# A change to a kernel

A Trainium2 kernel in raw Bass. Each change is traced through the code before it is run; then its result is given, and at the end why.

## The inputs

From the reference program:

~~~python
kernel_name = 'mk_xattn_ffn_d1_seqx_r8_f7d4ae'
~~~

The reference program's inputs, by name, type and shape:

~~~text
x: float32 [64, 128, 128]
ctx_1024: float32 [64, 120, 128]
fside_1x1xSxS2_0: float32 [1, 1, 128, 120]
L0_xattn_Wq: float32 [1024, 128]
L0_xattn_Wk: float32 [1024, 128]
L0_xattn_Wv: float32 [1024, 128]
L0_xattn_Wp: float32 [128, 1024]
L0_ffn_gate_w: float32 [8, 128]
L0_ffn_w_gate: float32 [8, 512, 128]
L0_ffn_w_up: float32 [8, 512, 128]
L0_ffn_w_down: float32 [8, 128, 512]
~~~

## The kernel

This version passes the check below. Parts that the changes do not touch are left out, as marked.

~~~python
from contextlib import ExitStack
import concourse.bass as bass
from concourse import mybir
ALU = mybir.AluOpType
ACT = mybir.ActivationFunctionType
AX = mybir.AxisListType.X
F32 = mybir.dt.float32
F16 = mybir.dt.float16
U32 = mybir.dt.uint32
EPS = 1e-5
WSCALE = 16.0
FRONT = 5
DRAIN = 4
PV_LAG = 4
SPLIT_LAG = PV_LAG + 1
PROJ_LAG = PV_LAG + 4
X1_GROUP = (PROJ_LAG + 3) % 4
def cross_attention_moe_kernel(nc, x, ctx_t, bias, wqkv_t, wp_t, gate_t, ffn_w, out):
    S, B, D = x.shape
    K = ctx_t.shape[2]
    HD = wqkv_t.shape[1] // 3
    PAIRS = wp_t.shape[1]
    H = 2 * PAIRS
    DH = HD // H
    GROUPS = 4
    GH = H // GROUPS
    GP = PAIRS // GROUPS
    E = gate_t.shape[1]
    I = ffn_w.shape[1] // (3 * E)
    CAP = S // E * 2
    WCH = ffn_w.shape[1] // B
    SCORE = float(D) ** -0.5 / (WSCALE * WSCALE)
    assert S == 128 and D == 128 and DH == 64 and B % 16 == 0 and CAP == 32
    QK = GP * (S + K)
    OW = DH + 1
    with ExitStack() as ctx:
        def sb(name, shape, dt):
            return ctx.enter_context(nc.sbuf_tensor(name, shape, dt))
        def sem(name):
            return ctx.enter_context(nc.semaphore(name))
        x_sb = sb("x_sb", [S, B, D], F32)
        xg_hi = sb("xg_hi", [S, B, D], F16)
        xg_lo = sb("xg_lo", [S, B, D], F16)
        ffn_hi = sb("ffn_hi", [D, 3 * E * I], F16)
        ffn_lo = sb("ffn_lo", [D, 3 * E * I], F16)
# ... lines 46 to 54 left out
def attention(nc, v):
    x, ctx_t, bias, wqkv_t, wp_t, gate_t, ffn_w = (v[n] for n in (
        "x", "ctx_t", "bias", "wqkv_t", "wp_t", "gate_t", "ffn_w"))
    S, B, D, K, HD, H, DH, E = (v[n] for n in ("S", "B", "D", "K", "HD", "H", "DH", "E"))
    PAIRS, GROUPS, GH, GP, WCH, SCORE, QK, OW = (v[n] for n in (
        "PAIRS", "GROUPS", "GH", "GP", "WCH", "SCORE", "QK", "OW"))
    x_sb, xg_hi, xg_lo, ffn_hi, ffn_lo, logits, ident, ident_h, iota, gate_sb = (v[n] for n in (
        "x_sb", "xg_hi", "xg_lo", "ffn_hi", "ffn_lo", "logits", "ident", "ident_h", "iota", "gate_sb"))
    with ExitStack() as ctx:
        def sb(name, shape, dt):
            return ctx.enter_context(nc.sbuf_tensor(name, shape, dt))
        def two(name, shape, dt):
            return [sb(f"{name}{i}", shape, dt) for i in range(2)]
        def bank(name):
            return ctx.enter_context(nc.psum_tensor(name, [128, 512], F32))
        sem = v["sem"]
        w_hi = sb("w_hi", [D, 3 * HD], F16)
        w_lo = sb("w_lo", [D, 3 * HD], F16)
        wp_sb = sb("wp_sb", [2 * DH, PAIRS, D], F32)
        wp_hi = sb("wp_hi", [2 * DH, PAIRS, D], F16)
        wp_lo = sb("wp_lo", [2 * DH, PAIRS, D], F16)
        bias_sb = sb("bias_sb", [S, K], F32)
        half = sb("half", [128, 2], F32)
        ctx_f = two("ctx_f", [D, K], F32)
        ctx_hi = two("ctx_hi", [D, K], F16)
        ctx_lo = two("ctx_lo", [D, K], F16)
        wst = two("wst", [D, WCH], F32)
        wsc = sb("wsc", [D, WCH], F32)
        stats = sb("stats", [S, 2, 6], F32)
        mv = sb("mv", [S, 2, 2], F32)
        vpe = sb("vpe", [S, 2], F32)
        rstd = sb("rstd", [S, 2], F32)
        xn = sb("xn", [S, D], F32)
        xn_hi = sb("xn_hi", [S, D], F16)
        xn_lo = sb("xn_lo", [S, D], F16)
        xn2 = sb("xn2", [S, D], F32)
        xT = two("xT", [D, 2, S], F16)
        x2T = sb("x2T", [D, S], F32)
# ... lines 93 to 98 left out
        BLOCKS = 2 * GH + 2 * GP
# ... lines 100 to 114 left out
        loaded_wv, loaded_wq, loaded_wk = sem("loaded_wv"), sem("loaded_wq"), sem("loaded_wk")
        loaded_b, loaded_xc, loaded_ffn = sem("loaded_b"), sem("loaded_xc"), sem("loaded_ffn")
        weight_parts = ((loaded_wv, slice(2 * HD, 3 * HD)), (loaded_wq, slice(0, HD)), (loaded_wk, slice(HD, 2 * HD)))
        const_ready = sem("const_ready")
        ident_h_ready = sem("ident_h_ready")
        w_hi_ready, w_ready = sem("w_hi_ready"), sem("w_ready")
        bias_ready = sem("bias_ready")
        ctx_ready, ffnw_ready = sem("ctx_ready"), sem("ffnw_ready")
        pool_chain = sem("pool_chain")
        x_stats_ready, x1_stats_ready, rsum_ready = sem("x_stats_ready"), sem("x1_stats_ready"), sem("rsum_ready")
        stats_ready, rstd_ready = sem("stats_ready"), sem("rstd_ready")
        xn_ready, xn2_ready = sem("xn_ready"), sem("xn2_ready")
        xg_ready = sem("xg_ready")
        xT_written, x2T_written = sem("xT_written"), sem("x2T_written")
        xn_parts_ready, xT_ready, x2T_ready = sem("xn_parts_ready"), sem("xT_ready"), sem("x2T_ready")
# ... lines 130 to 142 left out
        def live(b):
            return not isinstance(b, int) or 0 <= b < B
        def upto(count):
            return min(count, B) if isinstance(count, int) else count
        def some(count):
            return not isinstance(count, int) or count > 0
        def alone(eng):
            eng.nop(nofuse=True)
        def slots(eng, slot, end=last, loop_end=loop_end, first=first):
            for t in range(first, FRONT):
                slot(t, t % 2)
            with eng.Fori(FRONT, loop_end - 1, 2) as t:
                slot(t, FRONT % 2)
                slot(t + 1, (FRONT + 1) % 2)
            for t in range(loop_end, end):
                slot(t, t % 2)
        def behind(t, g, k):
            return t - 1 + (g - k) // GROUPS, (g - k) % GROUPS
        block = ctx.enter_context(nc.Block())
        @block.sync
        def _(sp):
            def load_x(b, par):
                if some(b):
                    sp.wait_ge(loaded_xc, 32 * b)
                    alone(sp)
                sp.dma_start(x_sb[:, b, :], x[:, b, :]).then_inc(loaded_xc, 16)
                if some(b - 1):
                    sp.wait_ge(ctx_ready, b - 1)
                    alone(sp)
                sp.dma_start(ctx_f[par][:, :], ctx_t[:, b, :]).then_inc(loaded_xc, 16)
            def load_ffn(b, par):
                if some(b):
                    sp.wait_ge(loaded_ffn, 16 * b)
                if some(b - 1):
                    sp.wait_ge(ffnw_ready, b - 1)
                alone(sp)
                src = ffn_w[:, bass.ds(b * WCH, WCH)] if not isinstance(b, int) else ffn_w[:, b * WCH:(b + 1) * WCH]
                sp.dma_start(wst[par][:, :], src).then_inc(loaded_ffn, 16)
            def turn(t, g):
                n = 4 * (t - 1) + g
                b5, g5 = behind(t, g, PV_LAG)
                blocks = slice(0 if live(t - 1) else 2 * GH, BLOCKS)
                if not live(t - 1) and not live(b5):
                    return
                if live(t - 1):
                    sp.wait_ge(p_lo_ready, n + 1)
                    alone(sp)
                    if some(n - GROUPS + 1):
                        sp.wait_ge(pv_written, n - GROUPS + 1)
                    alone(sp)
                if live(b5):
                    sp.wait_ge(o_lo_ready, 4 * b5 + g5 + 1)
                    alone(sp)
                    if some(4 * b5 + g5 - GROUPS + 1):
                        sp.wait_ge(proj_written, 4 * b5 + g5 - GROUPS + 1)
                    alone(sp)
                sp.dma_start_transpose(turned[g][:, blocks, :], parts[g][:, blocks, :].rearrange("p a b -> p (a b)")
                                       ).then_inc(moved[g], 16)
            def slot(t, par):
                for g in range(GROUPS):
                    turn(t, g)
                    if g == 0 and live(t + 2):
                        load_x(t + 2, par)
                    if g == 1 and live(t + 1):
                        load_ffn(t + 1, (par + 1) % 2)
            load_x(0, 0)
            slots(sp, slot, end=B + 3, loop_end=loop_end - 2)
        @block.gpsimd
        def _(pool):
            pool.memset(ident[:, :], 0.0).then_inc(pool_chain, 1)
            pool.memset(half[:, :], -0.5).then_inc(const_ready, 1)
            pool.memset(vpe[:, :], 1.0).then_inc(const_ready, 1)
            pool.memset(mv[:, :, :], 1.0).then_inc(const_ready, 1)
            for i in range(2):
                pool.memset(v_hi[i][:, :, DH:OW], 1.0).then_inc(const_ready, 1)
            for i in range(GROUPS):
                pool.memset(parts[i][:, :, :], 0.0).then_inc(const_ready, 1)
            pool.wait_ge(pool_chain, 1)
            pool.affine_select(out=ident[:, :], in_=ident[:, :], compare_op=ALU.not_equal, fill=1.0,
                               base=0, pattern=[[-1, 128]], channel_multiplier=1).then_inc(const_ready, 1)
            pool.iota(iota[:, :], pattern=[[1, 128]], base=0, channel_multiplier=0,
                      allow_small_or_imprecise_dtypes=True).then_inc(const_ready, 1)
            pool.wait_ge(const_ready, 11)
            pool.tensor_copy(ident_h[:, :], ident[:, :]).then_inc(ident_h_ready, 1)
            def upper_parts(t, g):
                if live(t - 1):
                    n = 4 * (t - 1) + g
                    pool.wait_ge(probs_ready, n + 1)
                    if some(t - 1):
                        pool.wait_ge(moved[g], 16 * (t - 1))
                    alone(pool)
                    pool.tensor_copy(p_parts[g][:, 0, :, 0:K], probs[g % 2][:, :, :]).then_inc(p_hi_ready, 1)
            def lower_o(t, g):
                b5, g5 = behind(t, g, SPLIT_LAG)
                if live(b5):
                    n = 4 * b5 + g5
                    pool.wait_ge(o_hi_ready, n + 1)
                    pool.tensor_tensor(o_parts[g5][:, 1, :, :], o_sb[g5 % 2][:, :, :], o_parts[g5][:, 0, :, :],
                                       ALU.subtract).then_inc(o_lo_ready, 1)
            def slot(t, par):
                c = chain(t)
                at = slice(t * WCH, (t + 1) * WCH) if isinstance(t, int) else bass.ds(t * WCH, WCH)
                i = (par + 1) % 2
                lower_o(t, 0)
                pool.wait_ge(stats_ready, t + 2)
                alone(pool)
                pool.tensor_scalar(vpe[:, :], mv[:, :, 1], EPS, None, ALU.add).then_inc(pool_chain, 1)
                pool.wait_ge(pool_chain, c[0])
                if some(upto(t + 1)):
                    pool.wait_ge(xn_ready, upto(t + 1))
                if some(t - 4):
                    pool.wait_ge(xn2_ready, t - 4)
                pool.tensor_tensor(rstd[:, :], vpe[:, :], half[:, :], ALU.pow).then_inc(rstd_ready, 1)
                if live(t + 1):
                    pool.wait_ge(loaded_xc, (t + 2) * 32)
                    if some(4 * t):
                        pool.wait_ge(v_written, 4 * t)
                    alone(pool)
                    pool.tensor_copy(ctx_hi[i][:, :], ctx_f[i][:, :]).then_inc(pool_chain, 1)
                if live(t):
                    if some(t):
                        pool.wait_ge(ffnw_ready, t)
                    pool.wait_ge(loaded_ffn, (t + 1) * 16)
                    alone(pool)
                    pool.tensor_scalar(wsc[:, :], wst[par][:, :], WSCALE, None, ALU.mult).then_inc(pool_chain, 1)
                upper_parts(t, 0)
                lower_o(t, 1)
                if live(t + 1):
                    pool.wait_ge(pool_chain, c[1])
                    pool.tensor_tensor(ctx_lo[i][:, :], ctx_f[i][:, :], ctx_hi[i][:, :],
                                       ALU.subtract).then_inc(ctx_ready, 1)
                    pool.wait_ge(xn_ready, t + 2)
                    if some(t + 1):
                        pool.wait_ge(xT_written, t + 1)
                    alone(pool)
                    pool.tensor_copy(xn_hi[:, :], xn[:, :]).then_inc(pool_chain, 1)
                    pool.wait_ge(pool_chain, c[3])
                    pool.tensor_tensor(xn_lo[:, :], xn[:, :], xn_hi[:, :], ALU.subtract).then_inc(xn_parts_ready, 1)
                upper_parts(t, 1)
                lower_o(t, 2)
                if live(t):
                    pool.wait_ge(pool_chain, c[2])
                    alone(pool)
                    pool.tensor_copy(ffn_hi[:, at], wsc[:, :]).then_inc(pool_chain, 1)
                if live(t - 4):
                    pool.wait_ge(xn2_ready, t - 3)
                    alone(pool)
                    pool.tensor_copy(xg_hi[:, t - 4, :], xn2[:, :]).then_inc(pool_chain, 1)
                upper_parts(t, 2)
                lower_o(t, 3)
                if live(t):
                    pool.wait_ge(pool_chain, c[4])
                    pool.tensor_tensor(ffn_lo[:, at], wsc[:, :], ffn_hi[:, at], ALU.subtract).then_inc(ffnw_ready, 1)
                if live(t - 4):
                    pool.wait_ge(pool_chain, c[5])
                    pool.tensor_tensor(xg_lo[:, t - 4, :], xn2[:, :], xg_hi[:, t - 4, :],
                                       ALU.subtract).then_inc(xg_ready, 1)
                upper_parts(t, 3)
            def chain(t):
                def before(lag, each):
                    return each * (t - lag) if not isinstance(t, int) else each * min(max(t - lag, 0), B)
                c = 1 + (t + 1) + before(-1, 2) + before(0, 2) + before(4, 1)
                out = [c + 1]
                for batch in (t + 1, t, t + 1, t, t - 4):
                    out.append(out[-1] + (1 if live(batch) else 0))
                return out
            slots(pool, slot)
        @block.scalar
        def _(act):
            for loaded_part, at in weight_parts:
                act.dma_start(w_f[:, at], wqkv_t[:, at]).then_inc(loaded_part, 16)
            act.dma_start(bias_sb[:, :], bias).then_inc(loaded_b, 16)
            act.dma_start(wp_sb[:, :, :], wp_t).then_inc(loaded_b, 16)
            act.dma_start(gate_sb[:, :], gate_t).then_inc(loaded_b, 16)
            for loaded_part, at in weight_parts:
                act.wait_ge(loaded_part, 16)
                nc.scalar.activation(w_hi[:, at], w_f[:, at], ACT.Copy, scale=WSCALE).then_inc(w_hi_ready, 1)
            def step(t, par, g):
                n = 4 * (t - 1) + g
                tw, gw, pw = (t, g - 1, par) if g else (t - 1, GROUPS - 1, (par + 1) % 2)
                if isinstance(t, int) and t == 0 and g == 0:
                    act.wait_ge(loaded_b, 48)
                    nc.scalar.activation(wp_hi[:, :, :].rearrange("p a b -> p (a b)"),
                                         wp_sb[:, :, :].rearrange("p a b -> p (a b)"), ACT.Copy,
                                         scale=WSCALE).then_inc(wp_hi_ready, 1)
                if live(tw):
                    act.wait_ge(v_written, 4 * tw + gw + 1)
                    if some(4 * (tw - 2) + gw + 1):
                        act.wait_ge(pv_written, 4 * (tw - 2) + gw + 1)
                    nc.scalar.copy(v_hi[pw][0:K, GH * gw:GH * (gw + 1), 0:DH],
                                   bk_b[gw % 2][0:K, 0:GH * DH].rearrange("p (a b) -> p a b", a=GH)).then_inc(v_hi_ready, 1)
                    act.wait_ge(qk_written, 4 * tw + gw + 1)
                    if some(4 * (tw - 2) + gw + 1):
                        act.wait_ge(scores_written, 4 * (tw - 2) + gw + 1)
                    nc.scalar.copy(qk[pw][:, gw, :], bk_a[:, 0:QK]).then_inc(qk_ready, 1)
                b5, g5 = behind(t, g, SPLIT_LAG)
                if live(b5):
                    act.wait_ge(o_ready, 4 * b5 + g5 + 1)
                    if some(b5 + 1):
                        act.wait_ge(moved[g5], 16 * (b5 + 1))
                    alone(act)
                    nc.scalar.copy(o_parts[g5][:, 0, :, :], o_sb[g5 % 2][:, :, :]).then_inc(o_hi_ready, 1)
                if gw == 2:
                    if live(tw - 4):
                        act.wait_ge(x2T_written, tw - 3)
                    if live(tw + 1):
                        act.wait_ge(xT_written, tw + 2)
                        if some(4 * tw):
                            act.wait_ge(qk_written, 4 * tw)
                        nc.scalar.copy(xT[(pw + 1) % 2][:, :, :].rearrange("p a b -> p (a b)"),
                                       xn_turned).then_inc(xT_ready, 1)
                    if live(tw - 4):
                        if some(tw - 4):
                            act.wait_ge(logits_written, tw - 4)
                        nc.scalar.copy(x2T[:, :], x2_turned).then_inc(x2T_ready, 1)
                if gw == GROUPS - 1 and live(tw - 4):
                    act.wait_ge(logits_written, tw - 3)
                    nc.scalar.copy(logits[:, tw - 4, :], gate_out).then_inc(logits_ready, 1)
                if live(t - 1):
                    act.wait_ge(neg_ready, n + 1)
                    if some(n - 1):
                        act.wait_ge(p_lo_ready, n - 1)
                    for i in range(GH):
                        e = nc.scalar.activation(probs[g % 2][:, i, :], neg[g % 2][:, i, :], ACT.Exp,
                                                 bias=negmax[g % 2][:, i:i + 1], scale=-1.0)
                    e.then_inc(probs_ready, 1)
            slots(act, lambda t, par: [step(t, par, g) for g in range(GROUPS)])
            step(last, last % 2, 0)
        @block.vector
        def _(dve):
            dve.wait_ge(const_ready, 11)
            def step(t, par, g):
                n = 4 * (t - 1) + g
                tw, gw, pw = (t, g - 1, par) if g else (t - 1, GROUPS - 1, (par + 1) % 2)
                if g == 0 and live(t + 1):
                    dve.wait_ge(loaded_xc, (t + 2) * 32)
                    if some(t + 1):
                        dve.wait_ge(stats_ready, t + 1)
                    alone(dve)
                    nc.vector.bn_stats(stats[:, 0, :], x_sb[:, t + 1, :]).then_inc(x_stats_ready, 1)
                if live(t - 1):
# ... lines 384 to 393 left out
                if g == 0:
                    if live(t + 1):
                        dve.wait_ge(x_stats_ready, t + 2)
                    if live(t - 4):
                        dve.wait_ge(x1_stats_ready, t - 3)
                        if some(t - 4):
                            dve.wait_ge(xn2_ready, t - 4)
                    if some(t + 1):
                        dve.wait_ge(rstd_ready, t + 1)
                    alone(dve)
                    for k in [k for k, b in ((0, t + 1), (1, t - 4)) if live(b)]:
                        a = nc.vector.bn_aggr(mv[:, k, :], stats[:, k, :])
                    a.then_inc(stats_ready, 1)
                if g == 1 and live(t + 1):
                    dve.wait_ge(rstd_ready, t + 2)
                    if some(t + 1):
                        dve.wait_ge(xn_parts_ready, t + 1)
                    nc.vector.tensor_scalar(xn[:, :], x_sb[:, t + 1, :], mv[:, 0, 0:1], rstd[:, 0:1],
                                            ALU.subtract, ALU.mult).then_inc(xn_ready, 1)
                if g == X1_GROUP and live(t - 3):
                    dve.wait_ge(proj_written, 4 * (t - 3) + 4)
                    nc.vector.scalar_tensor_tensor(
                        out=x_sb[:, t - 3, :], in0=bk_y[:, 0:D], scalar=1.0 / (WSCALE * WSCALE),
                        in1=x_sb[:, t - 3, :], op0=ALU.mult, op1=ALU.add).then_inc(x1_ready, 1)
                b4, g4 = behind(t, g, PV_LAG)
                o = bk_o[:, 0:GH * OW].rearrange("p (a b) -> p a b", a=GH)
# ... lines 420 to 424 left out
                if live(tw):
                    dve.wait_ge(v_hi_ready, 4 * tw + gw + 1)
                    at = slice(GH * gw, GH * (gw + 1))
                    nc.vector.tensor_tensor(v_lo[pw][0:K, at, :],
                                            bk_b[gw % 2][0:K, 0:GH * DH].rearrange("p (a b) -> p a b", a=GH),
                                            v_hi[pw][0:K, at, 0:DH], ALU.subtract).then_inc(v_lo_ready, 1)
                if live(b4):
                    dve.wait_ge(rsum_ready, 4 * b4 + g4 + 1)
                    if some(4 * b4 + g4 - 1):
                        dve.wait_ge(o_lo_ready, 4 * b4 + g4 - 1)
                    nc.vector.tensor_tensor(o_sb[g4 % 2][:, :, :], o[:, :, 0:DH],
                                            rsum[:, :].rearrange("p (a b) -> p a b", b=1).to_broadcast([S, GH, DH]),
                                            ALU.mult).then_inc(o_ready, 1)
                if g == X1_GROUP and live(t - 3):
                    dve.wait_ge(x1_ready, t - 2)
                    alone(dve)
                    nc.vector.bn_stats(stats[:, 1, :], x_sb[:, t - 3, :]).then_inc(x1_stats_ready, 1)
                if g == 1 and live(t - 4):
                    dve.wait_ge(rstd_ready, t + 2)
                    if some(t - 4):
                        dve.wait_ge(x2T_written, t - 4)
                    if some(t - 4):
                        dve.wait_ge(xg_ready, t - 4)
                    nc.vector.tensor_scalar(xn2[:, :], x_sb[:, t - 4, :], mv[:, 1, 0:1], rstd[:, 1:2],
                                            ALU.subtract, ALU.mult).then_inc(xn2_ready, 1)
                b1, g1 = behind(t, g, 1)
                if live(b1):
                    dve.wait_ge(p_hi_ready, 4 * b1 + g1 + 1)
                    nc.vector.tensor_tensor(p_parts[g1][:, 1, :, 0:K], probs[g1 % 2][:, :, :],
                                            p_parts[g1][:, 0, :, 0:K], ALU.subtract).then_inc(p_lo_ready, 1)
                if isinstance(t, int) and t == 1 and g == 0:
                    dve.wait_ge(wp_hi_ready, 1)
                    nc.vector.scalar_tensor_tensor(out=wp_lo[:, :, :], in0=wp_sb[:, :, :], scalar=WSCALE,
                                                   in1=wp_hi[:, :, :], op0=ALU.mult, op1=ALU.subtract).then_inc(wp_ready, 1)
            def slot(t, par):
                for g in range(GROUPS):
                    step(t, par, g)
            slot(first, first % 2)
            for i in range(3):
                at = weight_parts[i][1]
                dve.wait_ge(w_hi_ready, i + 1)
                nc.vector.scalar_tensor_tensor(out=w_lo[:, at], in0=w_f[:, at], scalar=WSCALE, in1=w_hi[:, at],
                                               op0=ALU.mult, op1=ALU.subtract).then_inc(w_ready, 1)
            dve.wait_ge(loaded_b, 48)
            nc.vector.tensor_scalar(bias_sb[:, :], bias_sb[:, :], 1.0 / SCORE, None,
                                    ALU.mult).then_inc(bias_ready, 1)
            dve.wait_ge(bias_ready, 1)
            slots(dve, slot, first=first + 1)
        @block.tensor
        def _(pe):
            pe.wait_ge(const_ready, 11)
            pe.wait_ge(ident_h_ready, 1)
            def product(out, lhs, rhs, **kw):
                (lh, ll), (rh, rl) = lhs, rhs
                nc.tensor.matmul(out, lh, rh, start=True, stop=False)
                nc.tensor.matmul(out, ll, rh, start=False, stop=False)
                return nc.tensor.matmul(out, lh, rl, start=False, stop=True)
            def step(t, par, g):
                n = 4 * (t - 1) + g
# ... lines 484 to 550 left out
                if g == 2:
# ... lines 552 to 555 left out
                    if live(t - 4):
                        if some(t - 4):
                            pe.wait_ge(x2T_ready, t - 4)
                        pe.wait_ge(xn2_ready, t - 3)
                        nc.tensor.transpose(x2_turned, xn2[:, :], ident[:, :]).then_inc(x2T_written, 1)
                    if live(t + 1):
                        pe.wait_ge(xn_parts_ready, t + 2)
# ... lines 563 to 571 left out
def routing(nc, v, scratch, bk_aff, bk_idx):
    S, B, E, CAP = (v[n] for n in ("S", "B", "E", "CAP"))
    logits, ident, pick, gain, sem = (v[n] for n in ("logits", "ident", "pick", "gain", "sem"))
    R = B // 16
    used = [0]
    def part(*shape):
        size = 1
        for n in shape:
            size *= n
        used[0] += size
        names = "abcd"[:len(shape)]
        dims = dict(zip(names, shape))
        flat = scratch[:, used[0] - size:used[0]]
        if len(shape) == 1:
            return flat
        return flat.rearrange(f"p ({' '.join(names)}) -> p {' '.join(names)}", **dims)
# ... lines 588 to 600 left out
    def done(dve, instruction):
        count[0] += 1
        instruction.then_inc(chain, 1)
        dve.wait_ge(chain, count[0])
    def take(dve, k, first, end):
        at, back = slice(8 * k, 8 * (k + 1)), end - first - 1
        for r in range(first, end):
            if k:
                dve.wait_ge(chain, count[0] - back)
            nc.vector.max(vals[:, r, at], affT[:, r, :]).then_inc(chain, 1)
            count[0] += 1
        for r in range(first, end):
# ... lines 613 to 620 left out
    def regrouped(pe, call, first, end):
        pe.wait_ge(idx_ready, call)
        nc.tensor.matmul(bk_idx[:, CAP * first:CAP * end], regroup.rearrange("p a b c d -> p (a b c d)"),
                         flat(idx_f[:, first:end, :]), start=True, stop=True).then_inc(idx_written, 1)
    def tokens(dve, call, first, end):
        quads = slice(4 * first, 4 * end)
        dve.wait_ge(chain, count[0])
        nc.vector.tensor_copy(idx_f[:, first:end, :], idx[:, first:end, :]).then_inc(idx_ready, 1)
        done(dve, nc.vector.transpose(flat(vals_T[:, first:end, :]), flat(vals[:, first:end, :])))
        done(dve, nc.vector.tensor_scalar(flat(gain[:, quads, :]), flat(vals_T[:, first:end, :]), 1.0 / WSCALE,
                                          None, ALU.mult))
        dve.wait_ge(idx_written, call)
        done(dve, nc.vector.tensor_copy(flat(idx_g[:, first:end, :]), bk_idx[:, CAP * first:CAP * end]))
        done(dve, nc.vector.transpose(pick[:, quads, :, :].rearrange("p a b c -> p (a b c)"),
                                      flat(idx_g[:, first:end, :])))
    with nc.Block() as block:
        @block.scalar
        def _(act):
            act.wait_ge(shifted_ready, 1)
            nc.scalar.activation(weights, shifted, ACT.Exp).then_inc(exp_ready, 1)
        @block.gpsimd
        def _(pool):
            columns = ident[:, :].rearrange("p (q j c g) -> p q j c g", q=4, j=4, c=E // 4)
            for j in range(4):
                for c in range(E // 4):
                    g = nc.gpsimd.tensor_copy(regroup[:, :, j, :, c], columns[:, :, j, c, :].rearrange("p q g -> p g q"))
            g.then_inc(regroup_ready, 1)
        @block.tensor
        def _(pe):
            pe.wait_ge(aff_ready, 1)
            for r in range(R):
                m = nc.tensor.transpose(bk_aff[:, S * r:S * (r + 1)], aff[:, r, :, :, :].rearrange("p a b c -> p (a b c)"),
                                        ident[:, :])
            m.then_inc(aff_written, 1)
            pe.wait_ge(regroup_ready, 1)
            regrouped(pe, 1, 0, 1)
        @block.vector
        def _(dve):
            def over_experts(a):
                return a.rearrange("p (a b) -> p a b", b=1).to_broadcast([S, B, E])
            done(dve, nc.vector.tensor_reduce(top, logits[:, :, :], AX, ALU.max))
            nc.vector.tensor_tensor(shifted, logits[:, :, :], over_experts(top), ALU.subtract).then_inc(shifted_ready, 1)
            dve.wait_ge(exp_ready, 1)
            done(dve, nc.vector.tensor_reduce(total, weights, AX, ALU.add))
            done(dve, nc.vector.reciprocal(share, total))
            for r in range(R):
                at = slice(16 * r, 16 * (r + 1))
                a = nc.vector.tensor_tensor(
                    aff[:, r, :, :, :].rearrange("p q j e -> p j q e"),
                    weights[:, at, :].rearrange("p (j q) e -> p j q e", j=4),
                    share[:, at].rearrange("p (j q c) -> p j q c", j=4, c=1).to_broadcast([S, 4, 4, E]), ALU.mult)
            a.then_inc(aff_ready, 1)
            dve.wait_ge(aff_written, 1)
            done(dve, nc.vector.tensor_copy(flat(affT), bk_aff))
            for k in range(CAP // 8):
                take(dve, k, 0, 1)
            tokens(dve, 1, 0, 1)
    return take, regrouped, tokens
def experts(nc, v):
    S, B, D, E, I, CAP = (v[n] for n in ("S", "B", "D", "E", "I", "CAP"))
    x_sb, xg_hi, xg_lo, ffn_hi, ffn_lo, ident_h, iota, pick, gain, out, sem = (v[n] for n in (
        "x_sb", "xg_hi", "xg_lo", "ffn_hi", "ffn_lo", "ident_h", "iota", "pick", "gain", "out", "sem"))
    R = B // 16
    M = 4
    T = M * 4 * CAP
    IC = I // 128
    UP, DOWN = E * I, 2 * E * I
    with ExitStack() as ctx:
        def sb(name, shape, dt):
            return ctx.enter_context(nc.sbuf_tensor(name, shape, dt))
        def two(name, shape, dt):
            return [sb(f"{name}{i}", shape, dt) for i in range(2)]
        def bank(name, dt=F32):
            return ctx.enter_context(nc.psum_tensor(name, [128, 2048 // mybir.dt.size(dt)], dt))
# ... lines 695 to 721 left out
        def some(count):
            return not isinstance(count, int) or count > 0
        def rounds(eng, step):
            def one(r, gather, scatter):
                step(r, 0, 0, gather, False)
                step(r, 1, 1, gather, scatter)
                with eng.Fori(2, E - 1, 2) as e:
                    step(r, e, 0, gather, False)
                    step(r, e + 1, 1, gather, False)
# ... lines 731 to 736 left out
        def quad_of(e, odd):
            if isinstance(e, int):
                return e // 2
            return (e - odd) // 2
# ... lines 741 to 743 left out
        def _(sp):
            def move(r, e):
                sp.wait_ge(y_lo_ready, E * r + e + 1)
                sp.nop(nofuse=True)
                if e == 0:
                    if some(M * r):
                        sp.wait_ge(scatter_written, M * r)
                to = slice(CAP * (e % 4), CAP * (e % 4 + 1))
                for q in range(4):
                    sp.dma_start(y_all[to, e // 4, q, :, :, :], y[CAP * q:CAP * (q + 1), :, :, :]).then_inc(y_moved, 16)
            def store(r, m):
                sp.wait_ge(out_ready, M * r + m + 1)
                sp.nop(nofuse=True)
                b = 16 * r + 4 * m
                at = bass.ds(b, 4) if not isinstance(b, int) else slice(b, b + 4)
                sp.dma_start(out[:, at, :], x_sb[:, at, :]).then_inc(stored, 16)
            def one(r, stores):
                for e in range(E):
                    if stores and e < M:
                        store(r - 1, e)
                    move(r, e)
            one(0, False)
            with sp.Fori(1, R, 1) as r:
                one(r, True)
            for m in range(M):
                store(R - 1, m)
            sp.wait_ge(stored, 16 * R * M)
        @block.tensor
        def _(pe):
            def turn(r1, m):
                a = 4 * r1 + m
                pe.wait_ge(hot_t_ready, a + 1)
                if some(a):
                    pe.wait_ge(hot_ready, a)
                for i in range(E):
                    t = nc.tensor.transpose(bk_h[:, i * 128:(i + 1) * 128], hot_t[:, i, :], ident_h[:, :])
                t.then_inc(hot_written, 1)
            def gather(r1, m, q, ahead=False):
# ... lines 782 to 784 left out
                if some(before):
                    pe.wait_ge(x_in_ready, before)
                bk = bk_ahead[a % 3] if ahead else bk_x
                G = E // 4
# ... lines 789 to 793 left out
            def projections(r, e, n, ic):
# ... lines 795 to 798 left out
                for bk, written, free, base in ((bk_g, gate_written, silu_ready, 0), (bk_u, up_written, hid_f_ready, UP)):
# ... lines 800 to 807 left out
                    nc.tensor.matmul(o, ffn_lo[:, at], hi, start=False, stop=False)
                    nc.tensor.matmul(o, ffn_hi[:, at], lo, start=False, stop=True).then_inc(written, 1)
            def down(n, e, par):
                pe.wait_ge(hid_lo_ready, IC * (n + 1))
# ... lines 812 to 822 left out
            def scatter(r, m, bk, groups=range(E // 4)):
                G = E // 4
# ... lines 825 to 840 left out
            def scattered(r):
                if some(M * r):
                    pe.wait_ge(out_ready, M * r)
            def step(r, e, odd, with_gather, with_scatter):
                n = E * r + e
                m = quad_of(e, odd)
                later = not isinstance(e, int) or e > 1
                projections(r, e, n, 0)
                if with_gather and odd:
                    gather(r + 1, m, 1)
                projections(r, e, n, 1)
                if with_gather:
                    if later and not odd:
                        scattered(r)
                    gather(r + 1, m, 2) if odd else turn(r + 1, m)
                projections(r, e, n, 2)
                if not (isinstance(n, int) and n == 0):
                    if later and not odd:
                        scattered(r)
                    down(n - 1, e - 1 if not isinstance(e, int) or e > 0 else E - 1, 1 - odd)
                if with_scatter:
                    scatter(r - 1, 0, bk_q[0])
                if with_gather:
                    gather(r + 1, m, 3 if odd else 0)
                projections(r, e, n, 3)
                if with_scatter:
                    scatter(r - 1, 1, bk_q[1])
                    pe.wait_ge(y_f_ready, n)
                    scatter(r - 1, 2, bk_q[2])
                    pe.wait_ge(hot_ready, min(4 * (r + 1), 4 * R) if isinstance(r, int) else 4 * r + 5)
                    scatter(r - 1, 3, bk_q[3])
            turn(0, 0)
# ... lines 873 to 887 left out
        def _(act):
            def x_in_part(r1, m, q, ahead=False):
                a = 4 * (4 * r1 + m) + q
                act.wait_ge(gather_written, a + 1)
                if some(IC * E * (r1 - 1)):
                    act.wait_ge(up_written, IC * E * (r1 - 1))
                bk = bk_ahead[a % 3] if ahead else bk_x
                for i in range(2):
                    c = nc.scalar.copy(x_in[:, r1 % 2, i, :, bass.ds(m * 128 + q * CAP, CAP)],
                                       bk[:, i * E * CAP:(i + 1) * E * CAP].rearrange("p (a b) -> p a b", a=E))
                c.then_inc(x_in_ready, 1)
            def gate(n, ic):
                k = IC * n + ic
                act.wait_ge(gate_written, k + 1)
                if some(k - 1):
                    act.wait_ge(hid_f_ready, k - 1)
                nc.scalar.activation(silu[ic % 2][:, :], bk_g[ic % 2][:, :], ACT.Silu,
                                     scale=1.0 / WSCALE).then_inc(silu_ready, 1)
            def hid_hi(n, ic, par):
                k = IC * n + ic
                act.wait_ge(hid_f_ready, k + 1)
                nc.scalar.copy(hid[0][par][:, ic, :], hid_f[ic % 2][:, :]).then_inc(hid_hi_ready, 1)
            def y_hi(n):
                act.wait_ge(y_f_ready, n + 1)
                if some(n):
                    act.wait_ge(y_moved, 64 * n)
                nc.scalar.copy(y[:, 0, :, :].rearrange("p a b -> p (a b)"), y_f[:, :]).then_inc(y_hi_ready, 1)
            def step(r, e, odd, with_gather, with_scatter):
                n = E * r + e
                m = quad_of(e, odd)
                first = isinstance(n, int) and n == 0
                if not first:
                    hid_hi(n - 1, IC - 1, 1 - odd)
                gate(n, 0)
                if with_gather and odd:
                    x_in_part(r + 1, m, 1)
                gate(n, 1)
                hid_hi(n, 0, odd)
                if with_gather and odd:
                    x_in_part(r + 1, m, 2)
                gate(n, 2)
                hid_hi(n, 1, odd)
                hid_hi(n, 2, odd)
                if with_gather and odd:
                    x_in_part(r + 1, m, 3)
                gate(n, 3)
                if not first:
                    y_hi(n - 1)
                if with_gather and not odd:
                    x_in_part(r + 1, m, 0)
            nc.scalar.activation(silu[0][:, 0:1], gain[:, 0, 0:1], ACT.Silu)
            for m in range(M):
                for q in range(4):
                    x_in_part(0, m, q, True)
            rounds(act, step)
            hid_hi(E * R - 1, IC - 1, 1)
            y_hi(E * R - 1)
        @block.gpsimd
        def _(pool):
            def hid_lo(n, ic, par):
                k = IC * n + ic
                pool.wait_ge(hid_hi_ready, k + 1)
                nc.gpsimd.tensor_tensor(hid[1][par][:, ic, :], hid_f[ic % 2][:, :], hid[0][par][:, ic, :],
                                        ALU.subtract).then_inc(hid_lo_ready, 1)
            def y_lo(n):
                pool.wait_ge(y_hi_ready, n + 1)
                part = [y[:, i, :, :].rearrange("p a b -> p (a b)") for i in range(2)]
                nc.gpsimd.tensor_tensor(part[1], y_f[:, :], part[0], ALU.subtract).then_inc(y_lo_ready, 1)
            def step(r, e, odd, with_gather, with_scatter):
                n = E * r + e
                first = isinstance(n, int) and n == 0
                if not first:
                    hid_lo(n - 1, IC - 1, 1 - odd)
                for ic in range(IC - 1):
                    hid_lo(n, ic, odd)
                if not first:
                    y_lo(n - 1)
            rounds(pool, step)
            hid_lo(E * R - 1, IC - 1, 1)
            y_lo(E * R - 1)
        @block.vector
        def _(dve):
            iota_e = iota[:, :].rearrange("p (a b) -> p a b", a=1).to_broadcast([128, E, S])
            def one_hot(dst, quad):
                return nc.vector.tensor_tensor(
                    dst, iota_e,
                    pick[:, quad, :, :].rearrange("p a (b c) -> p (a b) c", c=1).to_broadcast([128, E, S]), ALU.is_equal)
            def hot_rows(r1, m):
                a = 4 * r1 + m
                if some(a):
                    dve.wait_ge(hot_written, a)
                one_hot(hot_t[:, :, :], a).then_inc(hot_t_ready, 1)
            def hot_columns(r1, m, ahead=False):
                a = 4 * r1 + m
                dve.wait_ge(hot_written, a + 1)
                before = a - 1 if ahead else a
                if some(before):
                    dve.wait_ge(gather_written, 4 * before)
                nc.vector.tensor_copy((hot_ahead[m % 2] if ahead else hot)[:, :, :].rearrange("p a b -> p (a b)"),
                                      bk_h[:, :]).then_inc(hot_ready, 1)
            def hidden(n, ic):
                k = IC * n + ic
                dve.wait_ge(silu_ready, k + 1)
                dve.wait_ge(up_written, k + 1)
                if some(k - 1):
                    dve.wait_ge(hid_lo_ready, k - 1)
                nc.vector.tensor_tensor(hid_f[ic % 2][:, :], bk_u[ic % 2][:, :], silu[ic % 2][:, :],
                                        ALU.mult).then_inc(hid_f_ready, 1)
            def gated(n, r, e):
                dve.wait_ge(down_written, n + 1)
                if some(n):
                    dve.wait_ge(y_lo_ready, n)
                nc.vector.tensor_tensor(
                    y_f[:, :].rearrange("p (a b) -> p a b", a=M), bk_y[:, :].rearrange("p (a b) -> p a b", a=M),
                    gain[:, bass.ds(M * r, M), e].rearrange("p (a b) -> p a b", b=1).to_broadcast([128, M, D]),
                    ALU.mult).then_inc(y_f_ready, 1)
            def scatter_rows(a):
                m = a % M
                one_hot(back[:, m, :, :], a).then_inc(back_ready, 1)
            def add(r, m, bk):
                a = M * r + m
                dve.wait_ge(scatter_written, a + 1)
                at = x_sb[:, bass.ds(16 * r + 4 * m, 4), :]
                nc.vector.scalar_tensor_tensor(
                    out=at, in0=bk.rearrange("p (a b) -> p a b", a=4), scalar=1.0 / WSCALE,
                    in1=at, op0=ALU.mult, op1=ALU.add).then_inc(out_ready, 1)
            def step(r, e, odd, with_gather, with_scatter):
                n = E * r + e
                m = quad_of(e, odd)
                if with_gather and not odd:
                    hot_rows(r + 1, m)
                hidden(n, 0)
                hidden(n, 1)
                if with_gather and not odd:
                    hot_columns(r + 1, m)
                hidden(n, 2)
                if not odd and not (isinstance(n, int) and n == 0):
                    scatter_rows(M * r + m - 1)
                if not (isinstance(n, int) and n == 0):
                    if isinstance(e, int) and e == 0:
                        gated(n - 1, r - 1, E - 1)
                    else:
                        gated(n - 1, r, e - 1)
                if with_scatter:
                    add(r - 1, 0, bk_q[0])
                hidden(n, 3)
                if with_scatter:
                    for m in range(1, M):
                        add(r - 1, m, bk_q[m])
# ... lines 1037 to 1049 left out
def kernel(x, ctx_1024, fside_1x1xSxS2_0, L0_xattn_Wq, L0_xattn_Wk, L0_xattn_Wv, L0_xattn_Wp,
# ... lines 1051 to 1074 left out
    args = [nc.dram_tensor(name, a.shape, mybir.dt.from_np(a.dtype), kind="ExternalInput").ap()
            for name, a in arrays.items()]
    out = nc.dram_tensor("out", arrays["x"].shape, F32, kind="ExternalOutput").ap()
# ... lines 1078 to 1081 left out
~~~

## The check

Each version is built for the chip and then run in the instruction-level simulator with its race detector on. The run must end, and the outputs must be finite and agree with the reference within bounds. A version can fail by a data race, a semaphore race, a deadlock, NaN or inf, wrong values, a read of memory that it has not written, or a refusal by the build. The simulator fills memory that was never written with NaN and refuses most reads of bytes that still belong to an earlier tile.

## Change 1, to the kernel above

~~~diff
--- before.py
+++ after.py
@@ -74,15 +74,12 @@
         wp_hi = sb("wp_hi", [2 * DH, PAIRS, D], F16)
         wp_lo = sb("wp_lo", [2 * DH, PAIRS, D], F16)
         bias_sb = sb("bias_sb", [S, K], F32)
-        half = sb("half", [128, 2], F32)
         ctx_f = two("ctx_f", [D, K], F32)
         ctx_hi = two("ctx_hi", [D, K], F16)
         ctx_lo = two("ctx_lo", [D, K], F16)
         wst = two("wst", [D, WCH], F32)
-        wsc = sb("wsc", [D, WCH], F32)
         stats = sb("stats", [S, 2, 6], F32)
         mv = sb("mv", [S, 2, 2], F32)
-        vpe = sb("vpe", [S, 2], F32)
         rstd = sb("rstd", [S, 2], F32)
         xn = sb("xn", [S, D], F32)
         xn_hi = sb("xn_hi", [S, D], F16)
@@ -120,6 +117,7 @@
         w_hi_ready, w_ready = sem("w_hi_ready"), sem("w_ready")
         bias_ready = sem("bias_ready")
         ctx_ready, ffnw_ready = sem("ctx_ready"), sem("ffnw_ready")
+        ffn_hi_ready, xg_hi_ready = sem("ffn_hi_ready"), sem("xg_hi_ready")
         pool_chain = sem("pool_chain")
         x_stats_ready, x1_stats_ready, rsum_ready = sem("x_stats_ready"), sem("x1_stats_ready"), sem("rsum_ready")
         stats_ready, rstd_ready = sem("stats_ready"), sem("rstd_ready")
@@ -210,8 +208,6 @@
         @block.gpsimd
         def _(pool):
             pool.memset(ident[:, :], 0.0).then_inc(pool_chain, 1)
-            pool.memset(half[:, :], -0.5).then_inc(const_ready, 1)
-            pool.memset(vpe[:, :], 1.0).then_inc(const_ready, 1)
             pool.memset(mv[:, :, :], 1.0).then_inc(const_ready, 1)
             for i in range(2):
                 pool.memset(v_hi[i][:, :, DH:OW], 1.0).then_inc(const_ready, 1)
@@ -222,7 +218,7 @@
                                base=0, pattern=[[-1, 128]], channel_multiplier=1).then_inc(const_ready, 1)
             pool.iota(iota[:, :], pattern=[[1, 128]], base=0, channel_multiplier=0,
                       allow_small_or_imprecise_dtypes=True).then_inc(const_ready, 1)
-            pool.wait_ge(const_ready, 11)
+            pool.wait_ge(const_ready, 9)
             pool.tensor_copy(ident_h[:, :], ident[:, :]).then_inc(ident_h_ready, 1)
             def upper_parts(t, g):
                 if live(t - 1):
@@ -241,34 +237,27 @@
                                        ALU.subtract).then_inc(o_lo_ready, 1)
             def slot(t, par):
                 c = chain(t)
-                at = slice(t * WCH, (t + 1) * WCH) if isinstance(t, int) else bass.ds(t * WCH, WCH)
                 i = (par + 1) % 2
                 lower_o(t, 0)
                 pool.wait_ge(stats_ready, t + 2)
                 alone(pool)
-                pool.tensor_scalar(vpe[:, :], mv[:, :, 1], EPS, None, ALU.add).then_inc(pool_chain, 1)
-                pool.wait_ge(pool_chain, c[0])
                 if some(upto(t + 1)):
                     pool.wait_ge(xn_ready, upto(t + 1))
                 if some(t - 4):
                     pool.wait_ge(xn2_ready, t - 4)
-                pool.tensor_tensor(rstd[:, :], vpe[:, :], half[:, :], ALU.pow).then_inc(rstd_ready, 1)
+                alone(pool)
+                pool.tensor_scalar(rstd[:, :], mv[:, :, 1], EPS, -0.5, ALU.add, ALU.pow).then_inc(rstd_ready, 1)
                 if live(t + 1):
                     pool.wait_ge(loaded_xc, (t + 2) * 32)
                     if some(4 * t):
                         pool.wait_ge(v_written, 4 * t)
                     alone(pool)
                     pool.tensor_copy(ctx_hi[i][:, :], ctx_f[i][:, :]).then_inc(pool_chain, 1)
-                if live(t):
-                    if some(t):
-                        pool.wait_ge(ffnw_ready, t)
-                    pool.wait_ge(loaded_ffn, (t + 1) * 16)
-                    alone(pool)
-                    pool.tensor_scalar(wsc[:, :], wst[par][:, :], WSCALE, None, ALU.mult).then_inc(pool_chain, 1)
                 upper_parts(t, 0)
                 lower_o(t, 1)
                 if live(t + 1):
-                    pool.wait_ge(pool_chain, c[1])
+                    pool.wait_ge(pool_chain, c[0])
+                    alone(pool)
                     pool.tensor_tensor(ctx_lo[i][:, :], ctx_f[i][:, :], ctx_hi[i][:, :],
                                        ALU.subtract).then_inc(ctx_ready, 1)
                     pool.wait_ge(xn_ready, t + 2)
@@ -276,36 +265,22 @@
                         pool.wait_ge(xT_written, t + 1)
                     alone(pool)
                     pool.tensor_copy(xn_hi[:, :], xn[:, :]).then_inc(pool_chain, 1)
-                    pool.wait_ge(pool_chain, c[3])
+                    pool.wait_ge(pool_chain, c[1])
+                    alone(pool)
                     pool.tensor_tensor(xn_lo[:, :], xn[:, :], xn_hi[:, :], ALU.subtract).then_inc(xn_parts_ready, 1)
                 upper_parts(t, 1)
                 lower_o(t, 2)
-                if live(t):
-                    pool.wait_ge(pool_chain, c[2])
-                    alone(pool)
-                    pool.tensor_copy(ffn_hi[:, at], wsc[:, :]).then_inc(pool_chain, 1)
-                if live(t - 4):
-                    pool.wait_ge(xn2_ready, t - 3)
-                    alone(pool)
-                    pool.tensor_copy(xg_hi[:, t - 4, :], xn2[:, :]).then_inc(pool_chain, 1)
                 upper_parts(t, 2)
                 lower_o(t, 3)
-                if live(t):
-                    pool.wait_ge(pool_chain, c[4])
-                    pool.tensor_tensor(ffn_lo[:, at], wsc[:, :], ffn_hi[:, at], ALU.subtract).then_inc(ffnw_ready, 1)
                 if live(t - 4):
-                    pool.wait_ge(pool_chain, c[5])
+                    pool.wait_ge(xg_hi_ready, t - 3)
+                    alone(pool)
                     pool.tensor_tensor(xg_lo[:, t - 4, :], xn2[:, :], xg_hi[:, t - 4, :],
                                        ALU.subtract).then_inc(xg_ready, 1)
                 upper_parts(t, 3)
             def chain(t):
-                def before(lag, each):
-                    return each * (t - lag) if not isinstance(t, int) else each * min(max(t - lag, 0), B)
-                c = 1 + (t + 1) + before(-1, 2) + before(0, 2) + before(4, 1)
-                out = [c + 1]
-                for batch in (t + 1, t, t + 1, t, t - 4):
-                    out.append(out[-1] + (1 if live(batch) else 0))
-                return out
+                hi = 2 * (t + 1) if not isinstance(t, int) else 2 * min(t + 1, B)
+                return [1 + hi + (k if live(t + 1) else 0) for k in (1, 2)]
             slots(pool, slot)
         @block.scalar
         def _(act):
@@ -358,6 +333,15 @@
                 if gw == GROUPS - 1 and live(tw - 4):
                     act.wait_ge(logits_written, tw - 3)
                     nc.scalar.copy(logits[:, tw - 4, :], gate_out).then_inc(logits_ready, 1)
+                if g == 1 and live(t):
+                    at = slice(t * WCH, (t + 1) * WCH) if isinstance(t, int) else bass.ds(t * WCH, WCH)
+                    act.wait_ge(loaded_ffn, (t + 1) * 16)
+                    alone(act)
+                    nc.scalar.activation(ffn_hi[:, at], wst[par][:, :], ACT.Copy, scale=WSCALE).then_inc(ffn_hi_ready, 1)
+                if g == 2 and live(t - 4):
+                    act.wait_ge(xn2_ready, t - 3)
+                    alone(act)
+                    nc.scalar.copy(xg_hi[:, t - 4, :], xn2[:, :]).then_inc(xg_hi_ready, 1)
                 if live(t - 1):
                     act.wait_ge(neg_ready, n + 1)
                     if some(n - 1):
@@ -370,7 +354,7 @@
             step(last, last % 2, 0)
         @block.vector
         def _(dve):
-            dve.wait_ge(const_ready, 11)
+            dve.wait_ge(const_ready, 9)
             def step(t, par, g):
                 n = 4 * (t - 1) + g
                 tw, gw, pw = (t, g - 1, par) if g else (t - 1, GROUPS - 1, (par + 1) % 2)
@@ -447,6 +431,12 @@
                         dve.wait_ge(xg_ready, t - 4)
                     nc.vector.tensor_scalar(xn2[:, :], x_sb[:, t - 4, :], mv[:, 1, 0:1], rstd[:, 1:2],
                                             ALU.subtract, ALU.mult).then_inc(xn2_ready, 1)
+                if g == 2 and live(t):
+                    at = slice(t * WCH, (t + 1) * WCH) if isinstance(t, int) else bass.ds(t * WCH, WCH)
+                    dve.wait_ge(ffn_hi_ready, t + 1)
+                    alone(dve)
+                    nc.vector.scalar_tensor_tensor(out=ffn_lo[:, at], in0=wst[par][:, :], scalar=WSCALE, in1=ffn_hi[:, at],
+                                                   op0=ALU.mult, op1=ALU.subtract).then_inc(ffnw_ready, 1)
                 b1, g1 = behind(t, g, 1)
                 if live(b1):
                     dve.wait_ge(p_hi_ready, 4 * b1 + g1 + 1)
@@ -472,7 +462,7 @@
             slots(dve, slot, first=first + 1)
         @block.tensor
         def _(pe):
-            pe.wait_ge(const_ready, 11)
+            pe.wait_ge(const_ready, 9)
             pe.wait_ge(ident_h_ready, 1)
             def product(out, lhs, rhs, **kw):
                 (lh, ll), (rh, rl) = lhs, rhs
~~~

### Trace

1. Hunks in order.
 - Allocations: `half`, `wsc` and `vpe` go. Space only shrinks.
 - Semaphores: `ffn_hi_ready` and `xg_hi_ready` are added.
 - Pool constants: two memsets go; the `const_ready` waits on Pool, DVE and PE change from 11 to 9.
 - Pool `slot`: `rstd` comes from one `tensor_scalar` (ADD, POW) on `mv`. The `wsc`, `ffn_hi`, `ffn_lo` and `xg_hi` instructions leave. `xg_lo` stays behind `xg_hi_ready`. The `pool_chain` targets become `c[0]`, `c[1]`.
 - `chain`: rewritten.
 - ACT: `ffn_hi` at g == 1 and `xg_hi` at g == 2.
 - DVE: `ffn_lo` at g == 2, incrementing `ffnw_ready`.

2. `const_ready`. The remaining increments are `mv` 1, `v_hi` 2, `parts` 4, `affine_select` 1 and `iota` 1, which is 9. All three printed waits use 9. Pool's wait of 9 includes the `affine_select`, so `ident_h` still copies a finished `ident`.

3. `pool_chain`. Who still increments it? The `ident` memset (1), `ctx_hi` and `xn_hi`, the last two only when `live(t + 1)`.
 - t = -1: hi = 0, so targets are 2 and 3; `ctx_hi` makes 2 and `xn_hi` makes 3.
 - t = 0: hi = 2, targets 4, 5; counts 4, 5.
 - Loop trip t = 7: hi = 16, targets 18, 19; eight earlier slots (-1..6) gave 16, plus 1, then 18 and 19.
 - t = B-2: hi = 2(B-1), targets 2B and 2B+1, both reached.
 - From t = B-1 no chain wait is executed, as both sit under `live(t + 1)`.

 Only Pool increments it, and `xn_hi` is issued after the wait on `c[0]`, so no other increment can meet that wait.

4. `rstd`. `pool.tensor_scalar(rstd[:, :], mv[:, :, 1], EPS, -0.5, ALU.add, ALU.pow)` reads [128, 2] at step 2 elements and writes [128, 2] fp32, all in SBUF. The argument order matches the DVE call with `ALU.subtract, ALU.mult`. POW on Pool already appears in the old `tensor_tensor`; the Trainium skill does not say whether `tensor_scalar` takes POW there, so a small refusal risk stays.
 - Column 1 before batch 0 reaches it: `mv` is memset to 1.0, giving about 1, finite. Pool reads its own memset after `wait_ge(const_ready, 9)`.
 - Rewriting `mv`: DVE's `bn_aggr` in slot t waits `rstd_ready` t+1, which is the instruction of slot t-1 that read `mv`. The new read carries that increment itself.
 - Rewriting `rstd`: slot t waits `xn_ready` upto(t+1) and `xn2_ready` t-4, the two readers of slot t-1. At t = B+3 these are B and B-1, so the last earlier reader, batch B-2, is finished.
 - The removed `wait_ge(pool_chain, c[0])` protected `vpe`, which no longer exists in the printed code.

5. `ffn_hi` on ACT. Step (t, g = 1) waits `loaded_ffn` 16(t+1) and reads `wst[par]`. Does par name the loaded buffer? SP's slot -1 has par 1 and calls `load_ffn(0, 0)`; ACT's slot 0 has par 0. In the loop, t = 5 has par 1, and SP at t = 4 loads batch 5 into (0+1)%2 = 1. They agree.
 `load_ffn(b)` waits `loaded_ffn` 16b before it issues, so batch t+1 cannot supply part of the count for batch t: the DMA page's warning about two transfers sharing a semaphore is met.
 The value is fp16(16·w), as before. ACT takes an SBUF input and an immediate scale, and the Trainium skill's ScalarE page puts copy in every table set.

6. `ffn_lo` on DVE. Step (t, 2) waits `ffn_hi_ready` t+1, then forms `wst * WSCALE - ffn_hi`, the same residual. Both inputs start at partition 0, so the VectorE page's start-quadrant hazard does not arise. Is `wst` overwritten early? `load_ffn(b)` waits `ffnw_ready` b-1, meaning batches 0..b-2 are done. For b = 2 this is 1: DVE finished batch 0, and DVE had waited for ACT's read of it. Both readers of `wst[0]` are covered by that one wait.

7. `xg_hi` and `xg_lo`. ACT (t, 2) waits `xn2_ready` t-3, written by DVE (t, 1) for batch t-4. Pool then waits `xg_hi_ready` t-3. At t = 4 both waits are 1; at t = B+3 both are B. DVE's next `xn2` waits `xg_ready` t-4; at t = 5 that is 1, Pool's `xg_lo` of batch 0, itself after ACT's read. Pool's read of `xn2` is ordered through ACT after the DVE write. Each wait has one incrementing engine.

8. Cycles from `ffn_hi` and `ffn_lo`. Could DVE at (t, 2) wait for an ACT step that needs DVE past (t, 2)?
 ACT up to `ffn_hi` at (t, 1) needs `v_written`, `qk_written`, `o_ready` at lag 5, `moved` and `loaded_ffn`. The load for batch t is issued in SP slot t-1, g = 1, after turn(t-1, 1), whose `p_lo_ready` comes from DVE (t-1, 2). Its `ffnw_ready` t-1 comes from DVE (t-2, 2). Both are earlier than DVE (t, 2).
 DVE (t-1, 2) itself needs ACT (t-1, 1), which needs the load of SP slot t-2; the chain goes strictly backwards. For t = 0 the load comes in SP slot -1, where `turn` returns at once. PE's producing lines are partly left out, but their place in the flow is not changed.

9. Cycles from `xg_hi`. ACT (t, 2) needs DVE (t, 1)'s `xn2`, which needs Pool's `rstd` of slot t and `xg_ready` t-4 from Pool slot t-1. Pool reaches that `rstd` after `lower_o(t, 0)`, which needs `o_hi_ready` from ACT (t, 0), and `stats_ready` from DVE (t, 0). Earlier Pool work needs `probs_ready` up to ACT (t-1, 3). DVE (t, 1) also waits for `v_hi_ready` from ACT (t, 1). None needs ACT (t, 2). Pool's `xg_lo` comes after `lower_o(t, 3)`, which needs ACT (t, 3), already past `xg_hi`. No cycle closes.

10. Protection lost with the removed waits.
 - `ctx_hi[i]` is rewritten after `v_written` 4t; its Pool reader `ctx_lo` signals `ctx_ready`, which the V products need.
 - `xn_hi` is rewritten after `xT_written` t+1, and PE waits `xn_parts_ready` from `xn_lo` before that transpose.
 - `ctx_lo` and `xn_lo` keep their waits on their own producers, as the GPSIMD page's rule on consecutive Pool instructions demands.

11. Loop and indices. ACT and DVE run over the same default `slots` range as Pool, so `live(t)` stays true inside `Fori`. At t = B-1 the slice ends at B·WCH, the end of `ffn_hi`. For t = -1 and t ≥ B the guard skips it. ACT's extra `step(last, ..., 0)` has g = 0 and runs neither addition. Dynamic slices on these engines already occur in `logits[:, tw - 4, :]` and `x_sb[:, t + 1, :]`.

12. Left-out lines: where `w_f` lives is not printed, so an overlap with `ffn_hi` cannot be tested; nothing printed shows one.

13. Weighing: no printed access lacks an order, counts match at the ends and in the loop, and no wait cycle closes. The riskiest new access is the two-engine read of `wst` against the next load; it is closed by `sp.wait_ge(ffnw_ready, b - 1)` together with `dve.wait_ge(ffn_hi_ready, t + 1)`. The residual risk is the legality of ADD-then-POW on Pool and the unseen lines. The forecast is a pass.

Verdict before the run: it passes the check (chance of passing: 86 in 100).

### Result

The version was refused by the build.

~~~text
AssertionError: tensor_scalar on nc.gpsimd: op0=add and op1=pow must each be one of bypass, add, subtract, mult, max, min, is_equal, is_gt, is_ge, is_le, is_lt, the Pool engine's TENSOR_SCALAR op set (neuron-cc: NCC_IXCG966 "Instruction engine check failed (Pool)"; a bit-vector op pair is a Vector-engine-only form there, NCC_IBIR766). not_equal and the bit-vector ops run on nc.vector.tensor_scalar; divide, pow, mod and abs_max on neither engine's tensor_scalar
  line 208, in attention: @block.gpsimd
  line 284, in _: slots(pool, slot)
  line 151, in slots: slot(t, t % 2)
  line 249, in slot: pool.tensor_scalar(rstd[:, :], mv[:, :, 1], EPS, -0.5, ALU.add, ALU.pow).then_inc(rstd_ready, 1)
~~~

## Trying a fix

The message refuses `tensor_scalar` on `nc.gpsimd` with op0=add and op1=pow: Pool's set there contains add but not pow, and VectorE's form excludes pow too. Its call at line 249 is the change's fused `rstd` instruction, reached for the first slot through lines 284 and 151. Step 4 called this only a small risk, resting on the old `tensor_tensor` with POW, which is another instruction with its own set. A repair can add EPS with a lone ADD, then raise to -0.5 with `tensor_tensor`, whose exponent needs a tensor. That brings back `vpe` and `half`, and an ordering between the two Pool instructions. The `vpe` memset stays out, since the ADD writes all 128 by 2 elements. The `half` memset makes the constants 10, so all three waits rise from 9. No other printed Pool `tensor_scalar` remains.

~~~diff
--- before.py
+++ after.py
@@ -75,4 +75,5 @@
         wp_lo = sb("wp_lo", [2 * DH, PAIRS, D], F16)
         bias_sb = sb("bias_sb", [S, K], F32)
+        half = sb("half", [128, 2], F32)
         ctx_f = two("ctx_f", [D, K], F32)
         ctx_hi = two("ctx_hi", [D, K], F16)
@@ -81,4 +82,5 @@
         stats = sb("stats", [S, 2, 6], F32)
         mv = sb("mv", [S, 2, 2], F32)
+        vpe = sb("vpe", [S, 2], F32)
         rstd = sb("rstd", [S, 2], F32)
         xn = sb("xn", [S, D], F32)
@@ -119,4 +121,5 @@
         ctx_ready, ffnw_ready = sem("ctx_ready"), sem("ffnw_ready")
         ffn_hi_ready, xg_hi_ready = sem("ffn_hi_ready"), sem("xg_hi_ready")
+        vpe_ready = sem("vpe_ready")
         pool_chain = sem("pool_chain")
         x_stats_ready, x1_stats_ready, rsum_ready = sem("x_stats_ready"), sem("x1_stats_ready"), sem("rsum_ready")
@@ -209,4 +212,5 @@
         def _(pool):
             pool.memset(ident[:, :], 0.0).then_inc(pool_chain, 1)
+            pool.memset(half[:, :], -0.5).then_inc(const_ready, 1)
             pool.memset(mv[:, :, :], 1.0).then_inc(const_ready, 1)
             for i in range(2):
@@ -219,5 +223,5 @@
             pool.iota(iota[:, :], pattern=[[1, 128]], base=0, channel_multiplier=0,
                       allow_small_or_imprecise_dtypes=True).then_inc(const_ready, 1)
-            pool.wait_ge(const_ready, 9)
+            pool.wait_ge(const_ready, 10)
             pool.tensor_copy(ident_h[:, :], ident[:, :]).then_inc(ident_h_ready, 1)
             def upper_parts(t, g):
@@ -242,4 +246,6 @@
                 pool.wait_ge(stats_ready, t + 2)
                 alone(pool)
+                pool.tensor_scalar(vpe[:, :], mv[:, :, 1], EPS, None, ALU.add).then_inc(vpe_ready, 1)
+                pool.wait_ge(vpe_ready, t + 2)
                 if some(upto(t + 1)):
                     pool.wait_ge(xn_ready, upto(t + 1))
@@ -247,5 +253,5 @@
                     pool.wait_ge(xn2_ready, t - 4)
                 alone(pool)
-                pool.tensor_scalar(rstd[:, :], mv[:, :, 1], EPS, -0.5, ALU.add, ALU.pow).then_inc(rstd_ready, 1)
+                pool.tensor_tensor(rstd[:, :], vpe[:, :], half[:, :], ALU.pow).then_inc(rstd_ready, 1)
                 if live(t + 1):
                     pool.wait_ge(loaded_xc, (t + 2) * 32)
@@ -355,5 +361,5 @@
         @block.vector
         def _(dve):
-            dve.wait_ge(const_ready, 9)
+            dve.wait_ge(const_ready, 10)
             def step(t, par, g):
                 n = 4 * (t - 1) + g
@@ -463,5 +469,5 @@
         @block.tensor
         def _(pe):
-            pe.wait_ge(const_ready, 9)
+            pe.wait_ge(const_ready, 10)
             pe.wait_ge(ident_h_ready, 1)
             def product(out, lhs, rhs, **kw):
~~~

Both Pool instructions are the forms that the passing kernel built with. Slot -1 makes `vpe_ready` 1 and slot t makes it t + 2, so each wait matches its own ADD and `chain` keeps its counts. The next ADD follows `stats_ready`, hence `bn_aggr`, hence the previous POW. The two small tensors fitted before, and constants total 10. What remains is a second fault hidden by the refusal, in the moved ACT and DVE work or in left-out lines. Chance of passing: 87 in 100.

The patched version passed the check.

The run confirms that the lone ADD and the `tensor_tensor` POW build, and that the whole patched version passes in the simulator; it was not run on a chip. The patch cures the fault for the check and adds only the order that the two Pool instructions need. It gives up the fused instruction and the removal of `half` and `vpe`, but keeps the moved ffn and xg work. Leaving out the `vpe` memset was not tested alone.

## Why change 1 failed

The deciding rule is the build's, and it comes from the message: an op is judged by the instruction form and the engine together. Before the change, the power was a `tensor_tensor` with `half` as its exponent tensor, and the Pool `tensor_scalar` that fed it had one op, an allowed ADD. Removing `half` and `vpe` took away the operands that kept these lines legal.

On a chip. The build refuses this version, so no program exists and nothing reaches a chip.

The trace in hindsight. Step 4 went wrong. It wrote "POW on Pool already appears in the old `tensor_tensor`" and kept only "a small refusal risk", so it carried an op's legality from one instruction form to another without evidence.

The printed code held a hint, though not the rule: the passing kernel filled a constant buffer `half` with -0.5 and spent a second instruction on the power, although `tensor_scalar` takes two ops, as DVE's `ALU.subtract, ALU.mult` call shows. No printed `tensor_scalar` used `pow`. That deserved more than a small risk; the exact op set appears first in the message.

The trace's count of 9 was right for the failing version, and its `pool_chain` targets recount correctly; the patched version keeps those targets, since the ADD has its own `vpe_ready`. The run showed no second fault. Step 8 names only some of the waits, leaving out for example the turn's `o_lo_ready`, but its reading of SP's slot t-1 turn is right. No run tested the ordering of the failing version as it stood. Step 10 also gives a wrong reason for the waits before `ctx_lo` and `xn_lo`: the rule of the Trainium skill's GPSIMD page concerns partitions that a different core wrote, while here each instruction covers the same partitions as its producer, so each core reads what it wrote itself. Keeping the waits was still sound.

To carry over. When an op is moved or fused into a `tensor_scalar`, on Pool or on VectorE, check it against that instruction's own op set on that engine; an op accepted in `tensor_tensor` proves nothing for `tensor_scalar`.
